# Pacing of the Pool engine's embedding gathers: look-up progress replaces waits on products and landings

A Trainium2 kernel in raw Bass, reviewed for correctness before it was run.

## The reference

~~~python
import numpy as np
import jax
import jax.numpy as jnp
def _softmax(x, axis=-1):
    return jax.nn.softmax(x, axis=axis)
def _gelu(x):
    return jax.nn.gelu(x, approximate=True)
def _silu(x):
    return jax.nn.silu(x)
def _sigmoid(x):
    return jax.nn.sigmoid(x)
def _layernorm(x, axis=-1, eps=1e-05):
    m = jnp.mean(x, axis=axis, keepdims=True)
    v = jnp.var(x, axis=axis, keepdims=True)
    return (x - m) / jnp.sqrt(v + eps)
def _scatter_add(tgt, idx, src, axis=0):
    return tgt.at[idx].add(src)
def _segment_sum(src, seg, n):
    return jax.ops.segment_sum(src, seg, n)
kernel_name = 'mk_dlrm_tower_d1_rec_r8_8823ed'
def setup_inputs(seed: int=0):
    np.random.seed(seed)
    _w = jnp.asarray
    def _rec_inputs():
        import jax
        import jax.numpy as jnp
        _tk = jax.random.key(seed)
        dense_ctx = jax.random.normal(jax.random.fold_in(_tk, 190), (2048, 16), jnp.float32)
        ids = jnp.stack([jax.random.randint(jax.random.fold_in(_tk, 200 + f), (2048,), 0, v, jnp.int32) for f, v in enumerate([12500, 1000, 1250, 1000, 1000, 12500, 1250, 125000, 125000, 12500, 12500, 1000, 1250, 125000, 1250, 125000, 1250, 125000, 1000, 1250, 1250, 1250, 1250, 1000, 1000, 1250, 12500, 125000, 12500, 125000, 125000, 125000])], axis=1)
        tbl_0 = 0.05 * jax.random.normal(jax.random.fold_in(_tk, 500 + 0), (12500, 16), jnp.float32)
        tbl_1 = 0.05 * jax.random.normal(jax.random.fold_in(_tk, 500 + 1), (1000, 16), jnp.float32)
        tbl_2 = 0.05 * jax.random.normal(jax.random.fold_in(_tk, 500 + 2), (1250, 16), jnp.float32)
        tbl_3 = 0.05 * jax.random.normal(jax.random.fold_in(_tk, 500 + 3), (1000, 16), jnp.float32)
        tbl_4 = 0.05 * jax.random.normal(jax.random.fold_in(_tk, 500 + 4), (1000, 16), jnp.float32)
        tbl_5 = 0.05 * jax.random.normal(jax.random.fold_in(_tk, 500 + 5), (12500, 16), jnp.float32)
        tbl_6 = 0.05 * jax.random.normal(jax.random.fold_in(_tk, 500 + 6), (1250, 16), jnp.float32)
        tbl_7 = 0.05 * jax.random.normal(jax.random.fold_in(_tk, 500 + 7), (125000, 16), jnp.float32)
        tbl_8 = 0.05 * jax.random.normal(jax.random.fold_in(_tk, 500 + 8), (125000, 16), jnp.float32)
        tbl_9 = 0.05 * jax.random.normal(jax.random.fold_in(_tk, 500 + 9), (12500, 16), jnp.float32)
        tbl_10 = 0.05 * jax.random.normal(jax.random.fold_in(_tk, 500 + 10), (12500, 16), jnp.float32)
        tbl_11 = 0.05 * jax.random.normal(jax.random.fold_in(_tk, 500 + 11), (1000, 16), jnp.float32)
        tbl_12 = 0.05 * jax.random.normal(jax.random.fold_in(_tk, 500 + 12), (1250, 16), jnp.float32)
        tbl_13 = 0.05 * jax.random.normal(jax.random.fold_in(_tk, 500 + 13), (125000, 16), jnp.float32)
        tbl_14 = 0.05 * jax.random.normal(jax.random.fold_in(_tk, 500 + 14), (1250, 16), jnp.float32)
        tbl_15 = 0.05 * jax.random.normal(jax.random.fold_in(_tk, 500 + 15), (125000, 16), jnp.float32)
        tbl_16 = 0.05 * jax.random.normal(jax.random.fold_in(_tk, 500 + 16), (1250, 16), jnp.float32)
        tbl_17 = 0.05 * jax.random.normal(jax.random.fold_in(_tk, 500 + 17), (125000, 16), jnp.float32)
        tbl_18 = 0.05 * jax.random.normal(jax.random.fold_in(_tk, 500 + 18), (1000, 16), jnp.float32)
        tbl_19 = 0.05 * jax.random.normal(jax.random.fold_in(_tk, 500 + 19), (1250, 16), jnp.float32)
        tbl_20 = 0.05 * jax.random.normal(jax.random.fold_in(_tk, 500 + 20), (1250, 16), jnp.float32)
        tbl_21 = 0.05 * jax.random.normal(jax.random.fold_in(_tk, 500 + 21), (1250, 16), jnp.float32)
        tbl_22 = 0.05 * jax.random.normal(jax.random.fold_in(_tk, 500 + 22), (1250, 16), jnp.float32)
        tbl_23 = 0.05 * jax.random.normal(jax.random.fold_in(_tk, 500 + 23), (1000, 16), jnp.float32)
        tbl_24 = 0.05 * jax.random.normal(jax.random.fold_in(_tk, 500 + 24), (1000, 16), jnp.float32)
        tbl_25 = 0.05 * jax.random.normal(jax.random.fold_in(_tk, 500 + 25), (1250, 16), jnp.float32)
        tbl_26 = 0.05 * jax.random.normal(jax.random.fold_in(_tk, 500 + 26), (12500, 16), jnp.float32)
        tbl_27 = 0.05 * jax.random.normal(jax.random.fold_in(_tk, 500 + 27), (125000, 16), jnp.float32)
        tbl_28 = 0.05 * jax.random.normal(jax.random.fold_in(_tk, 500 + 28), (12500, 16), jnp.float32)
        tbl_29 = 0.05 * jax.random.normal(jax.random.fold_in(_tk, 500 + 29), (125000, 16), jnp.float32)
        tbl_30 = 0.05 * jax.random.normal(jax.random.fold_in(_tk, 500 + 30), (125000, 16), jnp.float32)
        tbl_31 = 0.05 * jax.random.normal(jax.random.fold_in(_tk, 500 + 31), (125000, 16), jnp.float32)
        _rk = jax.random.fold_in(_tk, 7)
        W_top1 = 0.0441942 * jax.random.normal(jax.random.fold_in(_tk, 801), (512, 512), jnp.float32)
        W_top2 = 0.0441942 * jax.random.normal(jax.random.fold_in(_tk, 802), (512, 256), jnp.float32)
        W_top3 = 0.0625 * jax.random.normal(jax.random.fold_in(_tk, 803), (256, 1), jnp.float32)
        b_top1 = jnp.zeros((512,), jnp.float32)
        b_top2 = jnp.zeros((256,), jnp.float32)
        return (dense_ctx, ids, tbl_0, tbl_1, tbl_2, tbl_3, tbl_4, tbl_5, tbl_6, tbl_7, tbl_8, tbl_9, tbl_10, tbl_11, tbl_12, tbl_13, tbl_14, tbl_15, tbl_16, tbl_17, tbl_18, tbl_19, tbl_20, tbl_21, tbl_22, tbl_23, tbl_24, tbl_25, tbl_26, tbl_27, tbl_28, tbl_29, tbl_30, tbl_31, W_top1, b_top1, W_top2, b_top2, W_top3)
    dense_ctx, ids, tbl_0, tbl_1, tbl_2, tbl_3, tbl_4, tbl_5, tbl_6, tbl_7, tbl_8, tbl_9, tbl_10, tbl_11, tbl_12, tbl_13, tbl_14, tbl_15, tbl_16, tbl_17, tbl_18, tbl_19, tbl_20, tbl_21, tbl_22, tbl_23, tbl_24, tbl_25, tbl_26, tbl_27, tbl_28, tbl_29, tbl_30, tbl_31, W_top1, b_top1, W_top2, b_top2, W_top3 = _rec_inputs()
    def _L0_rec_setup():
        import jax, jax.numpy as jnp
        import numpy as np
        def _pair_indices(num_fields: int):
            row, col = ([], [])
            for i in range(num_fields - 1):
                for j in range(i + 1, num_fields):
                    row.append(i)
                    col.append(j)
            return (np.asarray(row, dtype=np.int32), np.asarray(col, dtype=np.int32))
        key = jax.random.key(seed)
        B, F, D = (2048, 32, 16)
        x = jax.random.normal(key, (B, F, D), dtype=jnp.float32)
        return {'x': x}
    _L0_rec_all = _L0_rec_setup()
    _L0_rec_in = {k: v for k, v in _L0_rec_all.items() if k in ()}
    del _L0_rec_all
    return {'dense_ctx': dense_ctx, 'ids': ids, 'tbl_0': tbl_0, 'tbl_1': tbl_1, 'tbl_2': tbl_2, 'tbl_3': tbl_3, 'tbl_4': tbl_4, 'tbl_5': tbl_5, 'tbl_6': tbl_6, 'tbl_7': tbl_7, 'tbl_8': tbl_8, 'tbl_9': tbl_9, 'tbl_10': tbl_10, 'tbl_11': tbl_11, 'tbl_12': tbl_12, 'tbl_13': tbl_13, 'tbl_14': tbl_14, 'tbl_15': tbl_15, 'tbl_16': tbl_16, 'tbl_17': tbl_17, 'tbl_18': tbl_18, 'tbl_19': tbl_19, 'tbl_20': tbl_20, 'tbl_21': tbl_21, 'tbl_22': tbl_22, 'tbl_23': tbl_23, 'tbl_24': tbl_24, 'tbl_25': tbl_25, 'tbl_26': tbl_26, 'tbl_27': tbl_27, 'tbl_28': tbl_28, 'tbl_29': tbl_29, 'tbl_30': tbl_30, 'tbl_31': tbl_31, 'W_top1': W_top1, 'b_top1': b_top1, 'W_top2': W_top2, 'b_top2': b_top2, 'W_top3': W_top3}
def reference(dense_ctx, ids, tbl_0, tbl_1, tbl_2, tbl_3, tbl_4, tbl_5, tbl_6, tbl_7, tbl_8, tbl_9, tbl_10, tbl_11, tbl_12, tbl_13, tbl_14, tbl_15, tbl_16, tbl_17, tbl_18, tbl_19, tbl_20, tbl_21, tbl_22, tbl_23, tbl_24, tbl_25, tbl_26, tbl_27, tbl_28, tbl_29, tbl_30, tbl_31, W_top1, b_top1, W_top2, b_top2, W_top3):
    import jax
    import jax.numpy as jnp
    def _L0_rec_ref(x):
        import jax, jax.numpy as jnp
        import numpy as np
        def _pair_indices(num_fields: int):
            row, col = ([], [])
            for i in range(num_fields - 1):
                for j in range(i + 1, num_fields):
                    row.append(i)
                    col.append(j)
            return (np.asarray(row, dtype=np.int32), np.asarray(col, dtype=np.int32))
        num_fields = x.shape[1]
        row, col = _pair_indices(num_fields)
        return jnp.sum(x[:, row, :] * x[:, col, :], axis=2)
    e = jnp.stack([tbl_0[ids[:, 0]], tbl_1[ids[:, 1]], tbl_2[ids[:, 2]], tbl_3[ids[:, 3]], tbl_4[ids[:, 4]], tbl_5[ids[:, 5]], tbl_6[ids[:, 6]], tbl_7[ids[:, 7]], tbl_8[ids[:, 8]], tbl_9[ids[:, 9]], tbl_10[ids[:, 10]], tbl_11[ids[:, 11]], tbl_12[ids[:, 12]], tbl_13[ids[:, 13]], tbl_14[ids[:, 14]], tbl_15[ids[:, 15]], tbl_16[ids[:, 16]], tbl_17[ids[:, 17]], tbl_18[ids[:, 18]], tbl_19[ids[:, 19]], tbl_20[ids[:, 20]], tbl_21[ids[:, 21]], tbl_22[ids[:, 22]], tbl_23[ids[:, 23]], tbl_24[ids[:, 24]], tbl_25[ids[:, 25]], tbl_26[ids[:, 26]], tbl_27[ids[:, 27]], tbl_28[ids[:, 28]], tbl_29[ids[:, 29]], tbl_30[ids[:, 30]], tbl_31[ids[:, 31]]], axis=1)
    z = _L0_rec_ref(e)
    z = z.reshape(z.shape[0], -1)
    h = jnp.concatenate([z, dense_ctx], axis=1)
    h = jnp.maximum(h @ W_top1 + b_top1, 0.0)
    h = jnp.maximum(h @ W_top2 + b_top2, 0.0)
    y = h @ W_top3
    return y
_drawn_inputs = setup_inputs
def setup_inputs(seed=0):
    import zlib
    import numpy as np
    out = dict(_drawn_inputs(seed))
    spreads = {'b_top1': (0.0, 0.1), 'b_top2': (0.0, 0.1)}
    factors = {'tbl_0': 5.13,
     'tbl_1': 4.794,
     'tbl_2': 4.543,
     'tbl_3': 4.594,
     'tbl_4': 3.864,
     'tbl_5': 4.949,
     'tbl_6': 4.526,
     'tbl_7': 4.033,
     'tbl_8': 4.548,
     'tbl_9': 4.489,
     'tbl_10': 4.592,
     'tbl_11': 4.315,
     'tbl_12': 4.014,
     'tbl_13': 4.257,
     'tbl_14': 4.562,
     'tbl_15': 4.513,
     'tbl_16': 4.159,
     'tbl_17': 4.793,
     'tbl_18': 4.109,
     'tbl_19': 4.501,
     'tbl_20': 4.148,
     'tbl_21': 4.351,
     'tbl_22': 4.544,
     'tbl_23': 4.689,
     'tbl_24': 4.824,
     'tbl_25': 4.17,
     'tbl_26': 4.571,
     'tbl_27': 4.422,
     'tbl_28': 4.644,
     'tbl_29': 4.452,
     'tbl_30': 4.512,
     'tbl_31': 5.047}
    for name, (base, spread) in spreads.items():
        noise = np.random.default_rng([zlib.crc32(name.encode()), seed]).standard_normal(out[name].shape)
        drawn = base * np.exp(spread * noise) if base else spread * noise
        out[name] = jnp.asarray(drawn.astype(out[name].dtype))
    for name, factor in factors.items():
        out[name] = (out[name] * factor).astype(out[name].dtype)
    return out
~~~

## The kernel before

This version passed the check below.

Parts that the change does not touch are left out, as marked.

~~~python
from contextlib import ExitStack
import concourse.bass as bass
from concourse import mybir
P = 128
B, F, D = 2048, 32, 16
N_DENSE, H1, H2 = 16, 512, 256
N_PAIRS = F * (F - 1) // 2
TILES = B // P
CHUNKS = (N_PAIRS + N_DENSE) // P
LAST = N_PAIRS - (CHUNKS - 1) * P
F32 = mybir.dt.float32
BF16 = mybir.dt.bfloat16
F16 = mybir.dt.float16
I32 = mybir.dt.int32
ALU = mybir.AluOpType
ACT = mybir.ActivationFunctionType
AX = mybir.AxisListType
VOCABS = [12500, 1000, 1250, 1000, 1000, 12500, 1250, 125000, 125000, 12500, 12500, 1000, 1250, 125000, 1250, 125000,
          1250, 125000, 1000, 1250, 1250, 1250, 1250, 1000, 1000, 1250, 12500, 125000, 12500, 125000, 125000, 125000]
SMALL = [f for f in range(F) if VOCABS[f] == 1250] + [f for f in range(F) if VOCABS[f] == 1000]
LARGE = [f for f in range(F) if f not in SMALL]
FIELDS = SMALL + LARGE
S = len(SMALL)
TENS = sum(VOCABS[f] == 1250 for f in SMALL)
EIGHTS = S - TENS
ROWS = 125
CANDS = [VOCABS[f] // ROWS for f in SMALL]
CAND_AT = [sum(CANDS[:i]) for i in range(S + 1)]
N_CANDS = CAND_AT[S]
SLOTS = max(CANDS)
FAR = -2.0 ** 126
ROUNDS = [(0, 3), (3, 3), (6, 2), (8, 2), (10, 4), (14, 3)]
SUB = 16
EVEN = ROWS // 16 * 16
STRETCHES = [(0, 9), (9, 8)]
TURNED = 4
GROUPS = [7, 5, 3]
N_GATHERS = (TILES - 1) * (F - S)
GROUP_AT = [S + sum(GROUPS[:g]) for g in range(len(GROUPS) + 1)]
ROW_FROM = 3
ROW_ENDS = [k for k in range(N_GATHERS) if k % (F - S) in (6, F - S - 1)]
SHIFTS = (S - 1) // 2
CIRCLES = [(GROUPS[0] - 1) // 2, (GROUPS[1] - 1) // 2, 0]
SMALL_PLACE = SHIFTS
PLACES = [SHIFTS + GROUP_AT[g] + sum(CIRCLES[:g + 1]) for g in range(len(GROUPS))]
N_PLACES = SHIFTS + F + sum(CIRCLES)
PAIR_AT = [0, S * SHIFTS]
for g_, n_ in enumerate(GROUPS):
    PAIR_AT.append(PAIR_AT[-1] + n_ * GROUP_AT[g_])
    PAIR_AT.append(PAIR_AT[-1] + n_ * (n_ - 1) // 2)
TURN_SUMS = 2
SUM_AT = TURN_SUMS * P
N_SUMS = N_PAIRS - SUM_AT
LAST_SUM_AT = 3 * P
LAST_PIECES = [(1, 0, 3), (1, 3, 2), (2, 0, 1), (2, 1, 1), (2, 2, 1)]
def mlp_input_rows():
    rows = []
    def pair(i, j):
        a, b = sorted((FIELDS[i], FIELDS[j]))
        rows.append(a * (2 * F - a - 1) // 2 + b - a - 1)
    for k in range(SHIFTS, 0, -1):
        for i in range(S):
            pair(i, (i - k) % S)
    for a, n, circle in zip(GROUP_AT, GROUPS, CIRCLES):
        for j in range(a, a + n):
            for i in range(a):
                pair(j, i)
        if circle:
            for k in range(circle, 0, -1):
                for i in range(n):
                    pair(a + i, a + (i - k) % n)
        else:
            for k in range(1, n):
                for i in range(n - k):
                    pair(a + i, a + i + k)
    assert sorted(rows) == list(range(N_PAIRS))
    return rows + list(range(N_PAIRS, N_PAIRS + N_DENSE))
def runs_of(fields):
    runs = []
    for pos, f in enumerate(fields):
        if runs and runs[-1][1] + runs[-1][2] == f:
            runs[-1][2] += 1
        else:
            runs.append([pos, f, 1])
    return runs
def dlrm_tower(nc, dense, ids, small_ids, ids_dram, tables, w1, b1, w2, b2, w3, out):
    with ExitStack() as ctx:
        def sb(name, shape, dt=F32):
            return ctx.enter_context(nc.sbuf_tensor(name, shape, dt))
        def sem(name):
            return ctx.enter_context(nc.semaphore(name))
        emb = sb("emb", [P, TILES, N_PLACES * D])
        idx = sb("idx", [P, TILES, F], I32)
        tab = sb("tab", [ROWS, N_CANDS * D])
        turned_tab = sb("turned_tab", [ROWS, N_CANDS * D])
# ... lines 96 to 101 left out
        row_int = sb("row_int", [P, 1], I32)
        row = sb("row", [P, 1])
        minus_row = sb("minus_row", [P, 1])
        row_ten_int = sb("row_ten_int", [P, 1], I32)
# ... lines 106 to 115 left out
        far_eight = sb("far_eight", [P, EIGHTS * D * CANDS[TENS]], BF16)
        tenth = sb("tenth", [P, TILES, F], I32)
        of_ten = sb("of_ten", [P, TILES, F])
        of_eight = sb("of_eight", [P, TILES, F], I32)
        mask = sb("mask", [P, TILES, S * SLOTS], BF16)
        named_ten = sb("named_ten", [P, B], BF16)
        named_eight = sb("named_eight", [P, B], BF16)
# ... lines 123 to 135 left out
        bank = ctx.enter_context(nc.psum_tensor("bank", [P, 8, 512], F32))
        Z_BANK, E_BANK, H1_BANK, H2_BANK, LOOK_BANK = 0, 2, 3, 5, 6
        Y_COL = 2 * P
        PAIR_Y_BANK = 4
        END_H1_BANK, END_H2_BANK = (3, 4, 6, 7), (5, 0)
        CAND_BANK, CAND_COL = 3, 400
        WAKE_BANK, WAKES = 5, 12
        TURN_BANK = [(6, 7), (3, 4), (5, 3), (4, 5)]
# ... lines 144 to 156 left out
        groups_steps = sem("groups_steps")
        groups_stored = sem("groups_stored")
        gids_loaded = [sem(f"gids_loaded{i}") for i in range(2)]
        cand_steps = sem("cand_steps")
        masks_made = sem("masks_made")
        mask_turned = sem("mask_turned")
        named_made = sem("named_made")
        tab_loaded = [sem(f"tab_loaded{i}") for i in range(len(ROUNDS))]
        tab_turned = sem("tab_turned")
        first_onehot = sem("first_onehot")
        distance_made = sem("distance_made")
        onehot_made = sem("onehot_made")
        looked = sem("looked")
        picked = sem("picked")
        wrapped = sem("wrapped")
        landed = [[sem(f"landed{g}_{i}") for i in range(2)] for g in range(len(GROUPS))]
        last_landed = [sem(f"last_landed{i}") for i in range(len(LAST_PIECES))]
        e_copied = sem("e_copied")
        made = sem("made")
        last_made = sem("last_made")
        summed = sem("summed")
        z_summed = sem("z_summed")
        z_copied = sem("z_copied")
        h1_ready = sem("h1_ready")
        h1_done = sem("h1_done")
        h1_end = sem("h1_end")
        h2_ready = sem("h2_ready")
        h2_done = sem("h2_done")
        h2_end = sem("h2_end")
        y_ready = sem("y_ready")
        y_copied = sem("y_copied")
        stored = sem("stored")
        dense_v = dense.rearrange("(t p) m -> p t m", p=P)
        scratch = ids_dram[0:1, :, :].rearrange("k f b -> (k f b)")
        def cols_of(r):
            first, n = ROUNDS[r]
            return slice(CAND_AT[first] * D, CAND_AT[first + n] * D)
        def width_of(r):
            first, n = ROUNDS[r]
            return (CAND_AT[first + n] - CAND_AT[first]) * D
        def emb_at(t, place, n):
            return emb[:, bass.ds(t, 1), place * D:(place + n) * D]
        def strided(a, dims):
            return bass.AP(tensor=a.tensor, offset=a.offset, ap=[a.ap[0]] + dims)
        SMALL_STEP, GROUP0_STEP, CIRCLE0_STEP, GROUP1_STEP, CIRCLE1_STEP, BANK_STEP, LAST_STEP = range(7)
        GROUP_STEPS = [GROUP0_STEP, GROUP1_STEP, BANK_STEP]
        STEPS = 7
        def landings(t, g, i):
            return 16 * (t // 2 * GROUPS[g] + i + 1)
        COPIES = 3
        LAST_TILE = TILES - 1
        PAIRS = TILES // 2 - 1
        LAST_UNIT = PAIRS + 1
        def steps_done(t, step):
            return STEPS * t + step + 1
        def copies_done(t, copy):
            return COPIES * t + copy + 1
        def chunks_done(t, c):
            return CHUNKS * t + c + 1
        SUMS = 2
        def sums_done(t, k):
            return SUMS * t + k + 1
        def rounds_done(t, r):
            return len(ROUNDS) * t + r + 1
        def stretches_done(t, k):
            return len(STRETCHES) * (t - 1) + k + 1
        block = ctx.enter_context(nc.Block())
        def load_tables(eng, r, skip=0, count=None):
            first, n = ROUNDS[r]
            for i in range(first + skip, first + (count or n)):
                rows = tables[SMALL[i]].rearrange("(p x) d -> p (x d)", x=CANDS[i])
                at = slice(CAND_AT[i] * D, CAND_AT[i + 1] * D)
                eng.dma_start(tab[0:EVEN, at], rows[0:EVEN, :]).then_inc(tab_loaded[r], 16)
                eng.dma_start(tab[EVEN:ROWS, at], rows[EVEN:ROWS, :]).then_inc(tab_loaded[r], 16)
        @block.sync
        def _(sp):
            sp.dma_start(ids_flat[:], small_ids.rearrange("f (p n) -> p f n", n=SUB)).then_inc(flat_loaded, 16)
            load_tables(sp, 0)
            def load_gids(t):
                sp.dma_start(gids[:, t % 2, :], scratch[t * S * P:(t + 1) * S * P].rearrange("(o x) -> o x", o=1)
                             .to_broadcast([P, S * P])).then_inc(gids_loaded[t % 2], 16)
            def load_dense(t):
                sp.dma_start(z_last[:, t % 2, N_SUMS:N_SUMS + N_DENSE], dense_v[:, t, :]
                             ).then_inc(dense_loaded[t % 2], 16)
            def wait_for_row(gather):
                end = min((k for k in ROW_ENDS if k >= gather), default=None)
                if gather >= 0 and end is not None:
                    tile, place = end // (F - S), end % (F - S) + S
                    g = max(g for g in range(len(GROUPS)) if GROUP_AT[g] <= place)
                    sp.wait_ge(landed[g][tile % 2], landings(tile, g, place - GROUP_AT[g]))
            sp.wait_ge(groups_steps, 4)
            sp.dma_start(scratch.rearrange("(p x) -> p x", p=P), groups_f16[:].rearrange("p f n -> p (f n)")
                         ).then_inc(groups_stored, 16)
            load_tables(sp, 2)
            load_tables(sp, 4, 0, 2)
            sp.wait_ge(groups_stored, 16)
            load_gids(0)
            load_tables(sp, 4, 2)
            load_tables(sp, 5)
            load_gids(1)
            load_dense(0)
            load_dense(1)
            sp.dma_start(w1_sb[:], w1.rearrange("(c p) n -> p c n", p=P)).then_inc(w_loaded, 16)
            sp.dma_start(w2_sb[:], w2.rearrange("(c p) n -> p c n", p=P)).then_inc(w_loaded, 16)
            sp.dma_start(w3_sb[:], w3).then_inc(w_loaded, 16)
            sp.dma_start(b1_sb[:], b1).then_inc(w_loaded, 16)
            sp.dma_start(b2_sb[:], b2).then_inc(w_loaded, 16)
            sp.wait_ge(first_onehot, 1)
            load_gids(2)
            for t in range(2, TILES):
                if t + 1 < TILES:
                    sp.wait_ge(distance_made, stretches_done(t - 1, len(STRETCHES) - 1))
                    wait_for_row((t - 3) * (F - S) + ROW_FROM)
                    load_gids(t + 1)
                sp.wait_ge(summed, chunks_done(t - 2, CHUNKS - 1))
                load_dense(t)
            out_row = out.rearrange("b o -> o b")
            sp.wait_ge(y_copied, LAST_UNIT + 1)
            sp.dma_start(out_row[:, 0:LAST_TILE * P], y[:, 0:LAST_TILE * P]).then_inc(stored, 16)
            sp.wait_ge(y_copied, LAST_UNIT + 2)
            sp.dma_start(out_row[:, LAST_TILE * P:B], y[:, LAST_TILE * P:B]).then_inc(stored, 16)
            sp.wait_ge(stored, 32)
        @block.gpsimd
        def _(pool):
            nc.gpsimd.iota(row_int[:], pattern=[[1, 1]], base=0, channel_multiplier=1).then_inc(iotas_made, 1)
            nc.gpsimd.iota(cand_int[:], pattern=[[1, SLOTS]], base=0, channel_multiplier=0).then_inc(iotas_made, 1)
            nc.gpsimd.iota(field_int[:], pattern=[[1, TENS], [0, SLOTS]], base=0, channel_multiplier=0
                           ).then_inc(iotas_made, 1)
            nc.gpsimd.iota(place_int[:], pattern=[[1, TENS * SLOTS]], base=0, channel_multiplier=0
                           ).then_inc(iotas_made, 1)
            nc.gpsimd.memset(ident[:], 0.0).then_inc(ident_zeroed, 1)
            pool.wait_ge(ident_zeroed, 1)
            nc.gpsimd.affine_select(out=ident[:], in_=ident[:], compare_op=ALU.not_equal, fill=1.0, base=0,
                                    pattern=[[-1, P]], channel_multiplier=1).then_inc(ident_ready, 1)
            pool.wait_ge(first_ids_loaded, 16)
            for t in range(TILES):
                if t == 1:
                    pool.wait_ge(ids_loaded, 16)
                for g, n in enumerate(GROUPS):
                    if t >= 2:
                        pool.wait_ge(made, steps_done(t - 2, GROUP_STEPS[g]))
                    for i in range(n):
                        f = FIELDS[GROUP_AT[g] + i]
                        at = (PLACES[g] + i) * D
                        done = landed[g][t % 2]
                        if t == LAST_TILE:
                            for k, (group, first, count) in enumerate(LAST_PIECES):
                                if group == g and first <= i < first + count:
                                    done = last_landed[k]
                        nc.gpsimd.indirect_dma_start(
                            emb[:, t, at:at + D], None, tables[f],
                            bass.IndirectOffsetOnAxis(ap=idx[:, t, f:f + 1], axis=0)
                        ).then_inc(done, 16)
                        if t * (F - S) + GROUP_AT[g] + i - S in ROW_ENDS:
                            pool.wait_ge(done, landings(t, g, i))
        @block.vector
        def _(dve):
            nc.vector.memset(one[:], 1.0).then_inc(ones_made, 1)
            nc.vector.memset(y[:, 0:1], 0.0).then_inc(y_copied, 1)
            nc.vector.memset(y[:, 1:2], 0.0).then_inc(h1_done, 2)
            dve.wait_ge(iotas_made, 4)
            nc.vector.tensor_copy(row[:], row_int[:]).then_inc(row_steps, 1)
            nc.vector.tensor_scalar(minus_row[:], row_int[:], -1.0, None, ALU.mult).then_inc(consts_made, 1)
            nc.vector.tensor_copy(bank[:, CAND_BANK, CAND_COL:CAND_COL + SLOTS], cand_int[:]).then_inc(consts_made, 1)
            nc.vector.tensor_scalar(row_ten_int[:], row_int[:], 6554, None, ALU.mult).then_inc(row_steps, 1)
            dve.wait_ge(row_steps, 2)
            nc.vector.tensor_scalar(row_ten_int[:], row_ten_int[:], 16, None, ALU.logical_shift_right
                                    ).then_inc(row_steps, 1)
            dve.wait_ge(row_steps, 3)
            nc.vector.tensor_copy(row_ten[:], row_ten_int[:]).then_inc(row_steps, 1)
            dve.wait_ge(row_steps, 4)
            nc.vector.tensor_scalar(same_field[:], field_int[:].rearrange("p f c -> p (f c)"), row_ten[:], FAR,
                                    ALU.is_equal, ALU.mult).then_inc(others_steps, 1)
            nc.vector.tensor_scalar(same_place[:], place_int[:], row[:], -FAR, ALU.is_equal, ALU.mult
                                    ).then_inc(others_steps, 1)
            dve.wait_ge(others_steps, 2)
            nc.vector.tensor_tensor(others[:], same_field[:], same_place[:], ALU.add).then_inc(others_steps, 1)
            dve.wait_ge(others_steps, 3)
            for far, fields, n in ((far_ten, TENS, SLOTS), (far_eight, EIGHTS, CANDS[TENS])):
                nc.vector.tensor_copy(far[:].rearrange("p (f d c) -> p f d c", d=D, c=n),
                                      strided(others[:], [[SLOTS, fields], [0, D], [1, n]])).then_inc(others_steps, 1)
            dve.wait_ge(ident_ready, 1)
            nc.vector.tensor_copy(ident_bf[:], ident[:]).then_inc(ident_bf_ready, 1)
            dve.wait_ge(flat_loaded, 16)
            nc.vector.tensor_scalar(groups_int[:, 0:TENS, :], ids_flat[:, 0:TENS, :], 6554, None, ALU.mult
                                    ).then_inc(groups_steps, 1)
            nc.vector.tensor_scalar(groups_int[:, TENS:S, :], ids_flat[:, TENS:S, :], 3, None,
                                    ALU.logical_shift_right).then_inc(groups_steps, 1)
            dve.wait_ge(groups_steps, 2)
            nc.vector.tensor_scalar(groups_int[:, 0:TENS, :], groups_int[:, 0:TENS, :], 16, None,
                                    ALU.logical_shift_right).then_inc(groups_steps, 1)
            dve.wait_ge(groups_steps, 3)
            nc.vector.tensor_copy(groups_f16[:], groups_int[:]).then_inc(groups_steps, 1)
            def candidates(first, end, steps):
                tiles = slice(first, end)
                nc.vector.tensor_scalar(tenth[:, tiles, :], idx[:, tiles, :], 6554, None, ALU.mult
                                        ).then_inc(cand_steps, 1)
                nc.vector.tensor_scalar(of_eight[:, tiles, :], idx[:, tiles, :], 7, None, ALU.bitwise_and)
                dve.wait_ge(cand_steps, steps + 1)
                nc.vector.tensor_scalar(tenth[:, tiles, :], tenth[:, tiles, :], 16, None, ALU.logical_shift_right
                                        ).then_inc(cand_steps, 1)
                dve.wait_ge(cand_steps, steps + 2)
# ... lines 359 to 362 left out
                for at0, fields, cand in ((0, SMALL[0:TENS], of_ten), (TENS, SMALL[TENS:S], of_eight)):
                    for pos, f, count in runs_of(fields):
# ... lines 365 to 367 left out
                        nc.vector.tensor_tensor(
                            mask[:, tiles, at:at + count * SLOTS].rearrange("p t (f c) -> p t f c", c=SLOTS),
                            strided(c, [c.ap[1], c.ap[2], [0, SLOTS]]),
                            strided(number, [[0, end - first], [0, count], [1, SLOTS]]), ALU.is_equal
                        ).then_inc(masks_made, 1)
            dve.wait_ge(first_ids_loaded, 16)
# ... lines 374 to 376 left out
            def onehot_of_first():
                dve.wait_ge(gids_loaded[0], 16)
                nc.vector.tensor_scalar(onehot[:, 0, :, :].rearrange("p f (j n) -> p f j n", n=SUB),
                                        gids[0:ROWS, 0, :].rearrange("p (j f n) -> p f j n", f=S, n=SUB),
                                        row[0:ROWS, :], None, ALU.is_equal).then_inc(first_onehot, 1)
            def pick(t, r, look_bank=None):
                dve.wait_ge(looked, rounds_done(t, r))
                first, n = ROUNDS[r]
                from_bank = LOOK_BANK + r % 2 if look_bank is None else look_bank
                nc.vector.tensor_reduce(
                    emb_at(t, SMALL_PLACE + first, n).rearrange("p a x -> p (a x)"),
                    bank[:, from_bank, 0:width_of(r)].rearrange("p (x c) -> p x c", c=CANDS[first]),
                    AX.X, ALU.max).then_inc(picked, 1)
            def small_products(t, after=True):
                dve.wait_ge(e_copied, copies_done(t, 0))
# ... lines 392 to 394 left out
                nc.vector.tensor_tensor(
                    prod[:, 0:PAIR_AT[1] * D].rearrange("p (k x) -> p k x", k=SHIFTS),
                    strided(bank[:, E_BANK, 0:S * D], [[0, SHIFTS], [1, S * D]]),
                    strided(emb_at(t, 0, SHIFTS + S), [[D, SHIFTS], [1, S * D]]), ALU.mult).then_inc(made, 1)
            def group_with_before(t, g, first, n):
                a = GROUP_AT[g]
                at = PAIR_AT[1 + 2 * g] + first * a
                return nc.vector.tensor_tensor(
                    prod[:, at * D:(at + n * a) * D].rearrange("p (j i d) -> p j i d", j=n, d=D),
                    strided(emb_at(t, PLACES[g] + first, n), [[D, n], [0, a], [1, D]]),
                    strided(bank[:, E_BANK, 0:a * D], [[0, n], [D, a], [1, D]]), ALU.mult)
            def circle(t, g):
                a, n, k = GROUP_AT[g], GROUPS[g], CIRCLES[g]
                at = PAIR_AT[2 + 2 * g]
                return nc.vector.tensor_tensor(
                    prod[:, at * D:(at + k * n) * D].rearrange("p (k x) -> p k x", k=k),
                    strided(bank[:, E_BANK, a * D:(a + n) * D], [[0, k], [1, n * D]]),
                    strided(emb_at(t, PLACES[g] - k, k + n), [[D, k], [1, n * D]]), ALU.mult)
            def last_group_inside(t):
                g = len(GROUPS) - 1
                at = PAIR_AT[2 + 2 * g]
                for k in range(1, GROUPS[g]):
                    n = GROUPS[g] - k
                    last = nc.vector.tensor_tensor(
                        prod[:, at * D:(at + n) * D],
                        strided(emb_at(t, PLACES[g], n), [[1, n * D]]),
                        strided(emb_at(t, PLACES[g] + k, n), [[1, n * D]]), ALU.mult)
                    at += n
                return last
            def sum_pairs(t, place, first, end):
                nc.vector.tensor_reduce(z_last[:, place, first - SUM_AT:end - SUM_AT],
                                        prod[:, first * D:end * D].rearrange("p (a d) -> p a d", d=D),
                                        AX.X, ALU.add).then_inc(z_summed, 1)
            def window(t, place, lands, before=1, look=True, last=False):
                small_products(t, before > 0)
                if before == 0:
                    candidates(TURNED, TILES, 3)
                if look:
                    pick(t + 1, 0)
                    pick(t + 1, 1)
                dve.wait_ge(landed[0][place], lands * 16 * GROUPS[0])
                group_with_before(t, 0, 0, GROUPS[0]).then_inc(made, 1)
                if look:
                    pick(t + 1, 2)
                    pick(t + 1, 3)
                dve.wait_ge(e_copied, copies_done(t, 1))
                if before > 0:
                    dve.wait_ge(summed, chunks_done(t - 1, TURN_SUMS - 1))
                    dve.wait_ge(z_summed, sums_done(t - 1, 1))
                circle(t, 0).then_inc(made, 1)
                if last:
                    return
                dve.wait_ge(landed[1][place], lands * 16 * GROUPS[1])
                group_with_before(t, 1, 0, GROUPS[1]).then_inc(made, 1)
                if look:
                    pick(t + 1, 4)
                    pick(t + 1, 5)
                dve.wait_ge(e_copied, copies_done(t, 2))
                circle(t, 1).then_inc(made, 1)
                dve.wait_ge(made, steps_done(t, CIRCLE1_STEP))
                if before > 1:
                    dve.wait_ge(summed, chunks_done(t - 2, CHUNKS - 1))
                sum_pairs(t, place, SUM_AT, PAIR_AT[5])
                dve.wait_ge(landed[2][place], lands * 16 * GROUPS[2])
                group_with_before(t, 2, 0, GROUPS[2]).then_inc(made, 1)
                last_group_inside(t).then_inc(made, 1)
                dve.wait_ge(made, steps_done(t, LAST_STEP))
                sum_pairs(t, place, PAIR_AT[5], N_PAIRS)
            def last_fields(t, place):
                def piece(k):
                    g, first, n = LAST_PIECES[k]
                    dve.wait_ge(last_landed[k], 16 * n)
                    return group_with_before(t, g, first, n)
                row2 = GROUP_AT[2]
                dve.wait_ge(summed, chunks_done(t - 2, CHUNKS - 1))
                piece(0)
                piece(1).then_inc(made, 1)
                dve.wait_ge(e_copied, copies_done(t, 2))
                circle(t, 1)
# ... lines 474 to 481 left out
            onehot_of_first()
            for r in range(len(ROUNDS)):
                pick(0, r, look_bank=r)
            window(0, 0, 1, before=0)
            window(1, 1, 1, before=1)
            for j in range((TILES - 4) // 2):
                window(2 * j + 2, 0, j + 2, before=2)
                window(2 * j + 3, 1, j + 2, before=2)
            window(TILES - 2, 0, TILES // 2, before=2)
            window(LAST_TILE, 1, TILES // 2, before=2, look=False, last=True)
            last_fields(LAST_TILE, 1)
            t = LAST_TILE
            dve.wait_ge(w_loaded, 80)
            for k, n in enumerate((1, 3)):
                dve.wait_ge(h1_ready, 4 * LAST_UNIT + n + 1)
                nc.vector.tensor_scalar(h1T[:, n, 0:P], bank[:, END_H1_BANK[n], 0:P], b1_sb[:, n:n + 1], 0.0,
                                        ALU.add, ALU.max).then_inc(h1_end, 1)
            dve.wait_ge(h2_ready, 2 * LAST_UNIT + 2)
            nc.vector.tensor_scalar(h2T[:, 1, 0:P], bank[:, END_H2_BANK[1], 0:P], b2_sb[:, 1:2], 0.0,
                                    ALU.add, ALU.max).then_inc(h2_end, 1)
        @block.tensor
        def _(pe):
            n_masks = len(runs_of(SMALL[0:TENS])) + len(runs_of(SMALL[TENS:S]))
            def wake():
                for k in range(WAKES):
                    nc.tensor.matmul(bank[:, WAKE_BANK, :], ident_bf[:], far_ten[:, 0:512], start=True, stop=True)
            def turn_masks(k):
                for b, rows, first in ((TURN_BANK[k][0], TENS * SLOTS, 0),
# ... lines 510 to 514 left out
                    mm.then_inc(mask_turned, 1)
            def look_up(t, place, r, look_bank=None):
                first, n = ROUNDS[r]
                to_bank = LOOK_BANK + r % 2 if look_bank is None else look_bank
                w = CANDS[first] * D
                named, far, field, rows = ((named_ten, far_ten, first, TENS * SLOTS) if first < TENS else
# ... lines 521 to 523 left out
                for i in range(first, first + n):
                    look = bank[:, to_bank, (i - first) * w:(i - first + 1) * w]
                    mm = nc.tensor.matmul(look, onehot[:, place, i, :],
                                          turned_tab[:, CAND_AT[i] * D:CAND_AT[i + 1] * D],
                                          start=False, stop=(i == first + n - 1))
                mm.then_inc(looked, 1)
            def look_up_rounds(t, place, rounds):
                for r in rounds:
                    if r == 0:
                        pe.wait_ge(onehot_made, stretches_done(t, len(STRETCHES) - 1))
                    pe.wait_ge(picked, rounds_done(t, r) - 2)
                    look_up(t, place, r)
            def sum_chunk(t, place, c, step):
                pe.wait_ge(made, steps_done(t, step))
                v = prod[:, c * P * D:(c + 1) * P * D].rearrange("p (a d) -> p d a", d=D)
                for d in range(D):
# ... lines 540 to 552 left out
            def z_of(c, half):
                return zT[:, c, :, :].rearrange("p h b -> p (h b)") if half is None else zT[:, c, half, :]
            def layer1(unit, n, tiles, half=None):
                cols = P if half is not None else 2 * P
                if n == 0:
                    pe.wait_ge(z_copied, tiles)
# ... lines 559 to 565 left out
            def layer2(unit, m, cols=2 * P, together=False):
                if m == 0:
                    pe.wait_ge(y_copied, unit + 1)
                    pe.wait_ge(h1_done, 4 * unit + 4 + 2)
                elif not together:
                    pe.wait_ge(h2_done, 2 * unit + 1)
                for c in range(H1 // P):
# ... lines 573 to 628 left out
            pe.wait_ge(named_made, 2)
            for r in range(len(ROUNDS)):
                pe.wait_ge(tab_turned, r + 1)
                look_up(0, 0, r, look_bank=r)
# ... lines 633 to 637 left out
            odd_window(1, 0, 1, after_pair=False)
            for j in range((TILES - 4) // 2):
                even_window(2 * j + 2, j)
                odd_window(2 * j + 3, j, j + 2)
            even_window(TILES - 2, PAIRS - 1, ahead=False)
            layer1(PAIRS - 1, 3, TILES - 2)
            t = LAST_TILE
            layer2(PAIRS - 1, 0)
            layer2(PAIRS - 1, 1, together=True)
            layer3(PAIRS - 1)
            turn_sums(t - 1, 0, TILES // 2)
            layer1(PAIRS, 0, t, half=0)
            layer1(PAIRS, 1, t, half=0)
# ... lines 651 to 655 left out
            layer2(PAIRS, 1, P, together=True)
            pe.wait_ge(picked, rounds_done(t, len(ROUNDS) - 1))
            def add_chunks(chunks):
                for c in chunks:
# ... lines 660 to 665 left out
            add_chunks((0, 1))
            sum_chunk(t, 1, 2, GROUP1_STEP)
            layer3(PAIRS, H2_BANK, P)
            pe.wait_ge(z_copied, t + 2)
            add_chunks((2,))
            pe.wait_ge(z_summed, sums_done(t, 1))
            pe.wait_ge(dense_loaded[1], TILES // 2 * 16)
            turn(1, 3)
            pe.wait_ge(z_copied, t + 3)
            add_chunks((3,))
            pe.wait_ge(y_copied, LAST_UNIT + 1)
            for m in range(H2 // P):
                for c in range(H1 // P):
                    if m == 0 and c % 2 == 0:
                        pe.wait_ge(h1_done, 4 * LAST_UNIT + 2 + c // 2 + 1)
                    elif m == 0:
# ... lines 682 to 694 left out
        def _(act):
# ... lines 696 to 706 left out
            def distances(t, place, k, loads, after=True):
                first, n = STRETCHES[k]
                if k == 0:
                    act.wait_ge(gids_loaded[place], 16 * loads)
                    if after:
                        act.wait_ge(onehot_made, stretches_done(t - 1, len(STRETCHES) - 1))
                nc.scalar.activation(
                    distance[:, first * P:(first + n) * P].rearrange("p (f j n) -> p f j n", f=n, n=SUB),
                    gids[0:ROWS, place, :].rearrange("p (j f n) -> p f j n", f=S, n=SUB)[:, first:first + n, :, :],
                    ACT.Abs, bias=minus_row[0:ROWS, :]).then_inc(distance_made, 1)
            def onehots(t, place, k, after_look=True):
                first, n = STRETCHES[k]
                act.wait_ge(distance_made, stretches_done(t, k))
                if after_look and k == 0:
                    act.wait_ge(looked, rounds_done(t - 2, len(ROUNDS) - 1))
                nc.scalar.activation(onehot[:, place, first:first + n, :].rearrange("p f b -> p (f b)"),
                                     distance[:, first * P:(first + n) * P],
                                     ACT.Relu, bias=one[0:ROWS, :], scale=-1.0).then_inc(onehot_made, 1)
            def wrap(t):
                act.wait_ge(picked, rounds_done(t, len(ROUNDS) - 1))
                nc.scalar.copy(emb_at(t, 0, SHIFTS).rearrange("p a x -> p (a x)"),
                               emb_at(t, SMALL_PLACE + S - SHIFTS, SHIFTS).rearrange("p a x -> p (a x)")
                               ).then_inc(wrapped, 1)
            def copy_small(t, after=True):
                if after:
                    act.wait_ge(made, steps_done(t - 1, BANK_STEP))
                nc.scalar.copy(bank[:, E_BANK, 0:S * D], emb_at(t, SMALL_PLACE, S).rearrange("p a x -> p (a x)")
                               ).then_inc(e_copied, 1)
            def copy_group(t, g, read_step):
                act.wait_ge(made, steps_done(t, read_step))
                a, n, k = GROUP_AT[g], GROUPS[g], CIRCLES[g]
                nc.scalar.copy(bank[:, E_BANK, a * D:(a + n) * D],
                               emb_at(t, PLACES[g], n).rearrange("p a x -> p (a x)"))
# ... lines 740 to 762 left out
            def first_window():
                distances(2, 0, 0, 2)
                distances(2, 0, 1, 2)
                onehots(2, 0, 0)
                copy_group(0, 0, GROUP0_STEP)
                copy_named(1)
                onehots(2, 0, 1)
                copy_named(2)
                copy_group(0, 1, GROUP1_STEP)
                copy_named(3)
                wrap(1)
                copy_small(1)
            def even_window(t, unit, loads, ahead=True):
# ... lines 776 to 781 left out
                relu1(unit, 0)
                copy_group(t, 0, GROUP0_STEP)
                if ahead:
                    onehots(t + 2, 0, 1)
                relu1(unit, 1)
                copy_group(t, 1, GROUP1_STEP)
                wrap(t + 1)
                relu1(unit, 2)
                if not ahead:
                    relu1(unit, 3)
                copy_small(t + 1)
            def odd_window(t, unit, loads, after_pair=True):
# ... lines 794 to 798 left out
                onehots(t + 2, 1, 0)
                copy_group(t, 0, GROUP0_STEP)
                onehots(t + 2, 1, 1)
                if after_pair:
                    relu2(unit, 0)
                copy_group(t, 1, GROUP1_STEP)
                wrap(t + 1)
                if after_pair:
# ... lines 807 to 809 left out
            act.dma_start(idx[:, 0, :], ids[:, 0, :]).then_inc(first_ids_loaded, 16)
            act.dma_start(idx[:, 1:TILES, :], ids[:, 1:TILES, :]).then_inc(ids_loaded, 16)
            act.wait_ge(ones_made, 1)
            nc.scalar.activation(scrap[:], one[:], ACT.Relu)
            load_tables(act, 1)
            load_tables(act, 3)
            for r in range(len(ROUNDS)):
                turn_tables(r)
                if r == 1:
# ... lines 819 to 828 left out
            odd_window(1, 0, 2, after_pair=False)
            for j in range((TILES - 4) // 2):
                even_window(2 * j + 2, j, j + 3)
                odd_window(2 * j + 3, j, j + 3)
            even_window(TILES - 2, PAIRS - 1, 0, ahead=False)
            t = LAST_TILE
            relu2(PAIRS - 1, 0, together=True)
# ... lines 836 to 863 left out
def kernel(**inputs):
# ... lines 865 to 869 left out
    def given(name, a):
        a = np.ascontiguousarray(a)
        arrays[name] = a
        return nc.dram_tensor(name, a.shape, mybir.dt.from_np(a.dtype), kind="ExternalInput").ap()
# ... lines 874 to 882 left out
    args["ids_dram"] = nc.dram_tensor("small_ids_f16", (2, len(SMALL), B), F16, kind="Internal").ap()
    out = nc.dram_tensor("y_out", (B, 1), F32, kind="ExternalOutput").ap()
# ... lines 885 to 888 left out
~~~

## The change

The change paces the indirect gathers of the 15 large fields by the progress of the PE's table look-ups. After every run of five gathers, Pool waits for a chosen `looked` count, with a head start that shrinks from `LEAD = 4` to zero over the first tiles. Pool therefore no longer stops for its own gathers to land, nor for the products of two tiles earlier. SP no longer holds `load_gids` back to the end of a row of gathers.

~~~diff
--- before.py
+++ after.py
@@ -34,12 +34,11 @@
 EVEN = ROWS // 16 * 16
 STRETCHES = [(0, 9), (9, 8)]
 TURNED = 4
 GROUPS = [7, 5, 3]
-N_GATHERS = (TILES - 1) * (F - S)
 GROUP_AT = [S + sum(GROUPS[:g]) for g in range(len(GROUPS) + 1)]
-ROW_FROM = 3
-ROW_ENDS = [k for k in range(N_GATHERS) if k % (F - S) in (6, F - S - 1)]
+RUN = 5
+LEAD = 4
 SHIFTS = (S - 1) // 2
 CIRCLES = [(GROUPS[0] - 1) // 2, (GROUPS[1] - 1) // 2, 0]
 SMALL_PLACE = SHIFTS
 PLACES = [SHIFTS + GROUP_AT[g] + sum(CIRCLES[:g + 1]) for g in range(len(GROUPS))]
@@ -198,12 +197,9 @@
             return emb[:, bass.ds(t, 1), place * D:(place + n) * D]
         def strided(a, dims):
             return bass.AP(tensor=a.tensor, offset=a.offset, ap=[a.ap[0]] + dims)
         SMALL_STEP, GROUP0_STEP, CIRCLE0_STEP, GROUP1_STEP, CIRCLE1_STEP, BANK_STEP, LAST_STEP = range(7)
-        GROUP_STEPS = [GROUP0_STEP, GROUP1_STEP, BANK_STEP]
         STEPS = 7
-        def landings(t, g, i):
-            return 16 * (t // 2 * GROUPS[g] + i + 1)
         COPIES = 3
         LAST_TILE = TILES - 1
         PAIRS = TILES // 2 - 1
         LAST_UNIT = PAIRS + 1
@@ -237,14 +233,8 @@
                              .to_broadcast([P, S * P])).then_inc(gids_loaded[t % 2], 16)
             def load_dense(t):
                 sp.dma_start(z_last[:, t % 2, N_SUMS:N_SUMS + N_DENSE], dense_v[:, t, :]
                              ).then_inc(dense_loaded[t % 2], 16)
-            def wait_for_row(gather):
-                end = min((k for k in ROW_ENDS if k >= gather), default=None)
-                if gather >= 0 and end is not None:
-                    tile, place = end // (F - S), end % (F - S) + S
-                    g = max(g for g in range(len(GROUPS)) if GROUP_AT[g] <= place)
-                    sp.wait_ge(landed[g][tile % 2], landings(tile, g, place - GROUP_AT[g]))
             sp.wait_ge(groups_steps, 4)
             sp.dma_start(scratch.rearrange("(p x) -> p x", p=P), groups_f16[:].rearrange("p f n -> p (f n)")
                          ).then_inc(groups_stored, 16)
             load_tables(sp, 2)
@@ -265,9 +255,8 @@
             load_gids(2)
             for t in range(2, TILES):
                 if t + 1 < TILES:
                     sp.wait_ge(distance_made, stretches_done(t - 1, len(STRETCHES) - 1))
-                    wait_for_row((t - 3) * (F - S) + ROW_FROM)
                     load_gids(t + 1)
                 sp.wait_ge(summed, chunks_done(t - 2, CHUNKS - 1))
                 load_dense(t)
             out_row = out.rearrange("b o -> o b")
@@ -287,15 +276,19 @@
             nc.gpsimd.memset(ident[:], 0.0).then_inc(ident_zeroed, 1)
             pool.wait_ge(ident_zeroed, 1)
             nc.gpsimd.affine_select(out=ident[:], in_=ident[:], compare_op=ALU.not_equal, fill=1.0, base=0,
                                     pattern=[[-1, P]], channel_multiplier=1).then_inc(ident_ready, 1)
+            def wait_for_look_ups(row):
+                third = row - 2 - max(0, LEAD - row // 6)
+                window, part = divmod(third, 3)
+                tile, r = ((window + 1, 3), (window + 1, 5), (window + 2, 1))[part]
+                if window >= 0 and tile < TILES:
+                    pool.wait_ge(looked, rounds_done(tile, r))
             pool.wait_ge(first_ids_loaded, 16)
             for t in range(TILES):
                 if t == 1:
                     pool.wait_ge(ids_loaded, 16)
                 for g, n in enumerate(GROUPS):
-                    if t >= 2:
-                        pool.wait_ge(made, steps_done(t - 2, GROUP_STEPS[g]))
                     for i in range(n):
                         f = FIELDS[GROUP_AT[g] + i]
                         at = (PLACES[g] + i) * D
                         done = landed[g][t % 2]
@@ -306,10 +299,11 @@
                         nc.gpsimd.indirect_dma_start(
                             emb[:, t, at:at + D], None, tables[f],
                             bass.IndirectOffsetOnAxis(ap=idx[:, t, f:f + 1], axis=0)
                         ).then_inc(done, 16)
-                        if t * (F - S) + GROUP_AT[g] + i - S in ROW_ENDS:
-                            pool.wait_ge(done, landings(t, g, i))
+                        place = GROUP_AT[g] + i - S
+                        if place % RUN == RUN - 1 and (t, place) != (LAST_TILE, F - S - 1):
+                            wait_for_look_ups((F - S) // RUN * t + place // RUN)
         @block.vector
         def _(dve):
             nc.vector.memset(one[:], 1.0).then_inc(ones_made, 1)
             nc.vector.memset(y[:, 0:1], 0.0).then_inc(y_copied, 1)
~~~

## The check

The check is the build for the chip, then a run in the instruction-level simulator with its race detector on. The run must end, and the outputs must be finite and agree with the reference within bounds. The ways it can end:

A. it passes
B. a data race: two accesses to the same memory (SBUF, PSUM or DRAM) that nothing orders, a PSUM bank conflict among them
C. a semaphore race: a wait that different increments can meet, or an increment or clear that is not ordered with a wait and can change what the wait sees
D. deadlock or hang: instructions wait on each other for ever, whether the build finds the cycle, the simulator stops, or the run times out
E. NaN or inf turns up in an output or on the way
F. wrong values: finite, but they differ from the reference by more than the check allows
G. a read of memory that was never written or still holds another tile's data, or an access out of bounds
H. the build refuses the kernel: no space, an operand or instruction that the hardware rules do not allow, or a check of the builder such as low-precision accumulation
I. the chip stops the program with an error

## The review, before the run

**Geometry.** S = 17, so F − S = 15, with groups of 7, 5 and 3. RUN = 5 gives three runs per tile, and run number = 3t + place // 5. Group 0 fills places 0–6, group 1 places 7–11 and group 2 places 12–14.

**Data in `emb`.** It has a separate slice per tile, so a gather running ahead never overwrites live rows. Dropping the `made` wait creates no write-after-read hazard on the bytes.

**`landed` semaphores, the main risk.** `done = landed[g][t % 2]` is shared by tiles t and t + 2. DVE waits for `lands * 16 * GROUPS[g]`. That count proves that tile t landed only if no gather of tile t + 2 can increment before either the wait has passed or all of tile t's gathers have landed. The old `pool.wait_ge(made, steps_done(t - 2, GROUP_STEPS[g]))` gave exactly that order. The replacement must imply it through `looked`, then `pe.wait_ge(picked, rounds_done(t, r) - 2)`, then DVE program order.

What each part of window w implies:
- Part 0, `looked(w+1,3)`, implies `pick(w+1,1)`. In `window` this precedes the `landed[0]` wait of tile w.
- Part 1, `looked(w+1,5)`, implies `pick(w+1,3)`, after `landed[0]` but before `landed[1]`.
- Part 2, `looked(w+2,1)`, implies `pick(w+1,5)`, after `landed[1]` but before `landed[2]`.

Steady state, runs from 24 on: the wait before tile t + 2 has third = 3t + 3, which is window t + 1 part 0. All waits of tile t have passed, so this is safe. Leads of 1 and 2 also check out group by group, once the wait ahead of the run carries that lead.

Early runs:
- Run 5 gives third = 5 − 2 − 4 = −1, so window = −1 and there is no wait. Runs 0–6 issue with only the id loads awaited.
- Run 6 is tile 2, places 0–4. It adds up to 80 to `landed[0][0]`, where tile 0 contributes 112 and window 0 waits for 112.
- Six gathers of tile 0 plus one of tile 2 also make 112. So do the early engine increments of several gathers in flight.
- After run 6, third = 1, which implies only `pick(1,3)`. Run 7 then starts tile 2's group 1 on `landed[1][0]` before window 0's wait on it is known to have passed.
- After run 7, third = 2, and run 8 starts group 2 before the `landed[2][0]` wait.
- Before tile 3, run 8 gives third = 3, window 1 part 0, which does not cover tile 1's `landed[0][1]` wait.

The removed `pool.wait_ge(done, landings(t, g, i))` would at least have made tile 0's groups 0 and 2 land first. Issue order on one queue does not help. The Trainium skill's page "DMA: Bandwidth & Descriptors" says that a DMA's 16 increments come from engines that finish independently, and that when two DMAs in flight share a semaphore, a wait for the first one's count can pass before its data has landed. The kernel avoids this elsewhere with `tab_loaded[r]`, `last_landed[k]` and parity pairs.

**Deadlock.** The wait after run 3t + 2 is at latest `looked(t+1,3)`, which needs only `pick(t+1,1)`. The wait after run 3t + 1 is `looked(t+1,1)`, which needs `pick(t,5)` from window t − 1. None needs a gather that is still to be issued. The ends are guarded by `tile < TILES` and by the last-run exclusion. Safe.

**SP.** `load_gids(t + 1)` still waits for `distance_made` of t − 1, so the `gids` buffer and its semaphore stay ordered. `wait_for_row` carried no data dependence. Safe.

**Names.** No visible use of the removed constants remains. The argument `row` only shadows the tensor locally.

**Numerics, shapes, PSUM.** Untouched.

**Least trust:** the wait-free stretch up to run 6 and the lead-3 runs after it, against the `landed[0][0]` wait in window 0.

A 0.14, B 0.06, C 0.74, D 0.03, E 0.005, F 0.01, G 0.01, H 0.005, I 0.00

Forecast: C

## The result

The version failed with a semaphore race.

~~~text
SemaphoreRace: DVE (I-1017) waits for semaphore $135 landed0_0 >= 112, which can be met by Pool (I-164) (incremented it to 16), Pool (I-167) (incremented it to 32), Pool (I-170) (incremented it to 48), Pool (I-173) (incremented it to 64), Pool (I-176) (incremented it to 80), Pool (I-179) (incremented it to 96), Pool (I-182) (incremented it to 112) and also by Pool (I-179) (incremented it to 96), Pool (I-182) (incremented it to 112), Pool (I-255) (incremented it to 128), Pool (I-258) (incremented it to 144), Pool (I-261) (incremented it to 160), Pool (I-264) (incremented it to 176), Pool (I-267) (incremented it to 192): on hardware the wait may pass after either.
~~~

## The repair

A later version passed the same check. Against the failing version:

~~~diff
--- before.py
+++ after.py
@@ -192,18 +192,19 @@
             return slice(CAND_AT[first] * D, CAND_AT[first + n] * D)
         def width_of(r):
             first, n = ROUNDS[r]
             return (CAND_AT[first + n] - CAND_AT[first]) * D
         def emb_at(t, place, n):
             return emb[:, bass.ds(t, 1), place * D:(place + n) * D]
         def strided(a, dims):
             return bass.AP(tensor=a.tensor, offset=a.offset, ap=[a.ap[0]] + dims)
         SMALL_STEP, GROUP0_STEP, CIRCLE0_STEP, GROUP1_STEP, CIRCLE1_STEP, BANK_STEP, LAST_STEP = range(7)
+        GROUP_STEPS = [GROUP0_STEP, GROUP1_STEP, BANK_STEP]
         STEPS = 7
         COPIES = 3
         LAST_TILE = TILES - 1
         PAIRS = TILES // 2 - 1
         LAST_UNIT = PAIRS + 1
         def steps_done(t, step):
             return STEPS * t + step + 1
         def copies_done(t, copy):
             return COPIES * t + copy + 1
@@ -282,18 +283,20 @@
                 window, part = divmod(third, 3)
                 tile, r = ((window + 1, 3), (window + 1, 5), (window + 2, 1))[part]
                 if window >= 0 and tile < TILES:
                     pool.wait_ge(looked, rounds_done(tile, r))
             pool.wait_ge(first_ids_loaded, 16)
             for t in range(TILES):
                 if t == 1:
                     pool.wait_ge(ids_loaded, 16)
                 for g, n in enumerate(GROUPS):
+                    if t >= 2:
+                        pool.wait_ge(made, steps_done(t - 2, GROUP_STEPS[g]))
                     for i in range(n):
                         f = FIELDS[GROUP_AT[g] + i]
                         at = (PLACES[g] + i) * D
                         done = landed[g][t % 2]
                         if t == LAST_TILE:
                             for k, (group, first, count) in enumerate(LAST_PIECES):
                                 if group == g and first <= i < first + count:
                                     done = last_landed[k]
                         nc.gpsimd.indirect_dma_start(
~~~

## Which parts matter

Each of these was run through the same check:

- only the part of the repair at lines 201 to 201 (from `STEPS = 7`) of the failing version: failed with a semaphore race, as before

## Why

**The wait and the counts.** `landed[g][t % 2]` is one semaphore for the tiles of one parity; only the last tile's groups 1 and 2 go to `last_landed` instead. Group 0 has 7 gathers of 16 each, so one tile adds 112 to `landed0_0`. The wait for 112 is `dve.wait_ge(landed[0][place], lands * 16 * GROUPS[0])` with `lands` 1, which is `window(0, 0, 1, before=0)`. It proves that tile 0's seven gathers landed only if no gather of tile 2 can increment `landed0_0` before either that wait has passed or those seven gathers have landed.

**What Pool waits for after the change.** Runs of five are numbered three to a tile, so run 6 is tile 2, places 0 to 4.
- After run 5, `third = row - 2 - max(0, LEAD - row // 6)` gives 5 − 2 − 4 = −1. `divmod(-1, 3)` gives window −1, and `if window >= 0` skips the wait. Earlier runs give smaller numbers, so run 6 is issued with no `looked` wait before it.
- After run 6, `third` is 6 − 2 − 3 = 1, and Pool waits for `looked` at `rounds_done(1, 5)`. PE reaches that only after `pe.wait_ge(picked, rounds_done(t, r) - 2)`, that is `pick(1, 3)`. DVE issues `pick(1, 3)` in window 0 after the `landed[0]` wait. Places 5 and 6 of tile 2 are therefore ordered.

So exactly five group 0 gathers of tile 2 are unordered with the wait. They are the increments to 128, 144, 160, 176 and 192 in the message. Together with two gathers of tile 0 they make 7 × 16 = 112, which is the tool's second way of meeting the wait.

**What was lost.** The removed `pool.wait_ge(made, steps_done(t - 2, GROUP_STEPS[g]))` supplied the order. For tile 2, group 0, it waits for `made` ≥ 2, which DVE's `group_with_before(t, 0, 0, GROUPS[0]).then_inc(made, 1)` reaches after the `landed[0]` wait.

**The same gap elsewhere, by count from the waits printed.** Run 7 uses `landed[1][0]` behind `pick(1, 3)`, which precedes window 0's `landed[1]` wait. Run 8 uses `landed[2][0]` behind `pick(1, 5)`, which precedes the `landed[2]` wait. Tile 3 has the same gaps, and run 12 (tile 4) has the group 0 one: its preceding wait gives `third` 6 and reaches only `pick(3, 1)`. The tool reported only the first.

**The repair.** The restored `made` wait removes the race and is a cure. For groups 0, 1 and 2 of tile 0 it asks for `made` 2, 4 and 6, each incremented by a product that follows the matching `landed` wait. Later tiles of each parity follow the same pattern. `GROUP_STEPS` is only the table that the wait reads; the run with that line alone failed as before. `wait_for_row`, the landing waits after the row ends and the two old row constants stay deleted in the passing version, so the check does not need them. `RUN`, `LEAD` and `wait_for_look_ups` stay as they were.

**Not settled.** Setting `LEAD` to 2 would, by the same counting, cover the runs after the first lead-2 wait, but it was not run, nor were the early runs under it. Nothing shows either whether the old landing waits alone would have satisfied the checker.

## On a chip

It could do harm: the Trainium skill's page "DMA: Bandwidth & Descriptors" says that engines finish independently and that a wait on a semaphore shared by DMAs in flight can pass before the earlier data lands, with stale reads observed in one test program. Here DVE would multiply tile 0 embeddings that had not arrived. Because that page orders each engine's increments behind its own earlier writes, one engine would have to reach the 31st gather while another had not finished the first seven; nothing shown says how often that happens.

## The review in hindsight

The review was right in letter and place. Its method was translating each `looked` wait into the last `pick` that it implies and then finding that pick among the `landed` waits in `window`. With "Run 5 gives third = 5 − 2 − 4 = −1, so window = −1 and there is no wait", it showed run 6 to be free, and it named the `landed[0][0]` wait in window 0 as the place to distrust.

Its example of "Six gathers of tile 0 plus one of tile 2" differs from the tool's two plus five, but rests on the same unordered run. It also said that the old `made` wait "gave exactly that order", and the repair restores that line. It did not say that places 5 and 6 of tile 2 are already covered, which explains why the message lists five gathers and not seven; its statement that the wait after run 6 implies `pick(1,3)` was enough to show it.

## What to carry to other kernels

When a wait that seems to protect a buffer is removed, check whether it also kept two generations of increments apart on a shared semaphore; giving each tile its own memory does not do that. For every cumulative wait, count which later increments can be issued before it passes. If a pacing formula has a warm-up term, work it out for the first trips as well as the steady state, because here, by count, the steady state was ordered and some early runs were not.
